# A change to a kernel

A Trainium2 kernel in Tile for eight cores. Each change is traced through the code before it is run; then its result is given, and at the end why.

## The inputs

From the reference program:

~~~python
kernel_name = 'mk_conv_preact_d1_conv_nhwc768_r2_8650c2'
_drawn_inputs = setup_float32
def setup_float32(seed: int=0):
    np.random.seed(seed)
    _w = jnp.asarray
    def _rec_inputs():
        import jax
        import jax.numpy as jnp
        _gk = jax.random.key(0)
        x = -0.0002221 + 1 * jax.random.normal(jax.random.fold_in(_gk, 1), (8, 32, 32, 384), jnp.float32)
        return x
    x = _rec_inputs()
    def _L0_conv_setup():
        import jax, jax.numpy as jnp
        import numpy as np
        DIM = 384
        NUM_BLOCKS = 4
        BLOCK = DIM // NUM_BLOCKS
        SCALE = 0.02
        def _block_mul(t, w):
            return jnp.einsum('...bd,bdk->...bk', t, w)
        key = jax.random.key(0)
        ks = jax.random.split(key, 7)
        x = jax.random.normal(ks[0], (8, 32, 32, DIM), dtype=jnp.float32)
        w1 = SCALE * jax.random.normal(ks[1], (2, NUM_BLOCKS, BLOCK, BLOCK), dtype=jnp.float32)
        b1 = SCALE * jax.random.normal(ks[2], (2, NUM_BLOCKS, BLOCK), dtype=jnp.float32)
        w2 = SCALE * jax.random.normal(ks[3], (2, NUM_BLOCKS, BLOCK, BLOCK), dtype=jnp.float32)
        b2 = SCALE * jax.random.normal(ks[4], (2, NUM_BLOCKS, BLOCK), dtype=jnp.float32)
        lim = 1.0 / np.sqrt(DIM)
        bias_w = jax.random.uniform(ks[5], (DIM, DIM), minval=-lim, maxval=lim, dtype=jnp.float32)
        bias_b = jax.random.uniform(ks[6], (DIM,), minval=-lim, maxval=lim, dtype=jnp.float32)
        return {'x': x, 'w1': w1, 'b1': b1, 'w2': w2, 'b2': b2, 'bias_w': bias_w, 'bias_b': bias_b}
    _L0_conv_all = _L0_conv_setup()
    _L0_conv_in = {k: v for k, v in _L0_conv_all.items() if k in ('w1', 'b1', 'w2', 'b2', 'bias_w', 'bias_b')}
    del _L0_conv_all
    return {'x': x, 'L0_conv_w1': _L0_conv_in['w1'], 'L0_conv_b1': _L0_conv_in['b1'], 'L0_conv_w2': _L0_conv_in['w2'], 'L0_conv_b2': _L0_conv_in['b2'], 'L0_conv_bias_w': _L0_conv_in['bias_w'], 'L0_conv_bias_b': _L0_conv_in['bias_b']}
def setup_float32(seed=0):
    import zlib
    import numpy as np
    out = dict(_drawn_inputs(seed))
    spreads = {}
    factors = {'L0_conv_b1': 8.0}
    for name, (base, spread) in spreads.items():
        noise = np.random.default_rng([zlib.crc32(name.encode()), seed]).standard_normal(out[name].shape)
        drawn = base * np.exp(spread * noise) if base else spread * noise
        out[name] = jnp.asarray(drawn.astype(out[name].dtype))
    for name, factor in factors.items():
        out[name] = (out[name] * factor).astype(out[name].dtype)
    return out
def setup_inputs():
    return {k: jnp.asarray(v).astype(jnp.bfloat16) for k, v in setup_float32(0).items()}
~~~

## The kernel

This version passes the check below.

~~~python
import numpy as np
import ml_dtypes
from concourse import mybir, bass
from concourse.libnrt import PhysicalAddress, get_dma_mask_from_physical, logical_to_physical_core_id
BF = mybir.dt.bfloat16
F32 = mybir.dt.float32
AF = mybir.ActivationFunctionType
ALU = mybir.AluOpType
def input_shard_spec():
    return {"x": (("core_a", "core_b", "hbm"), None, None, None)}
def _tables():
    th = 2 * np.pi / 32
    n = np.arange(32)
    D = np.zeros((4, 32, 16, 4, 2))
    for h4 in range(4):
        for k in range(16):
            D[h4, :, k, h4, 0] = np.cos(th * k * n)
            D[h4, :, k, h4, 1] = -np.sin(th * k * n)
        D[h4, :, 0, h4, 1] = np.cos(np.pi * n)
    D = D.reshape(128, 128)
    I = np.eye(128)
    C = np.cos(th * np.outer(n, n))
    S = np.sin(th * np.outer(n, n))
    G3 = np.zeros((2, 32, 2, 2, 2, 32))
    for k in range(2):
        G3[k, :, 0, 0, k] = C / 32
        G3[k, :, 0, 1, k] = -S / 32
        G3[k, :, 1, 0, k] = S / 32
        G3[k, :, 1, 1, k] = C / 32
    G32 = np.tile(G3[0][:, :, :, 0].reshape(32, 128), (4, 1))
    G3 = G3.reshape(2, 8, 4, 256).transpose(1, 0, 2, 3)
    G3 = np.tile(G3.reshape(64, 256), (2, 1))
    C5 = C.reshape(32, 4, 2, 4) / 32
    S5 = S.reshape(32, 4, 2, 4) / 32
    HA = np.zeros((2, 2, 32, 2, 2, 4, 2, 2, 4, 2))
    for k in range(2):
        for w in range(2):
            HA[k, w, :, k, 0, :, :, w, :, 0] = C5
            HA[k, w, :, k, 1, :, :, w, :, 0] = -S5
            HA[k, w, :, k, 0, :, :, w, :, 1] = S5
            HA[k, w, :, k, 1, :, :, w, :, 1] = C5
    H0 = HA[:, :, :, 0].copy()
    H0[0, 0, :, :, :, :, 0, :, 1] = 0
    HA = HA.reshape(128, 512)
    H0 = H0.reshape(128, 256)
    H16 = np.zeros((128, 4, 2, 2, 4, 2))
    H16[0:32, :, :, 0, :, 1] = C5
    H16[32:64, :, :, 0, :, 1] = -S5
    H16[65, :, :, 0, :, 0] = 1.0
    HB = np.zeros((128, 2, 2, 4, 2))
    HB[64, 0, :, 0, 1] = 1.0
    HB[66, 0, :, 0, 0] = 1.0
    H16[66, 0, 0, :, 0, 0] = 1.0
    H16[66, 0, 0, 0, 0, 1] = 1.0
    H16[64, 0, 0, 1, 0, 1] = 1.0
    H16 = H16.reshape(128, 128)
    HB = HB.reshape(128, 32)
    ind = np.zeros((128, 2, 8, 2, 4))
    ind[::32, :, 0, :, 0] = 32.0
    ind = ind.reshape(128, 128)
    ind16 = np.zeros((128, 32))
    ind16[::32, 0] = 32.0
    W7 = np.zeros((4, 2, 2, 4, 2, 2, 2, 4, 32))
    for p in range(8):
        for kk in range(2):
            kw = 2 * p + kk
            re = (1.0 if kw == 0 else 2.0) * np.cos(th * kw * n)
            im = np.cos(np.pi * n) if kw == 0 else -2.0 * np.sin(th * kw * n)
            for h4 in range(4):
                for e in range(2):
                    W7[p % 4, e, kk, h4, 0, p // 4, e, h4] = re
                    W7[p % 4, e, kk, h4, 1, p // 4, e, h4] = im
    W7 = W7.reshape(128, 512)
    g = np.arange(128) // 4
    A = (g[:, None] == g[None, :]) / 12288.0
    bf = lambda a: np.ascontiguousarray(a).astype(ml_dtypes.bfloat16)
    return (bf(np.concatenate([D, I], 1)),
            bf(np.concatenate([G3, G32, ind, ind16], 1)),
            bf(np.concatenate([HA, H0, H16, HB, W7], 1)), A.astype(np.float32))
def kernel(tc, ins, outs):
    nc = tc.nc
    x = ins["x"]
    out = outs[0]
    tA, tB, tC, tM = _tables()
    dA = nc.inline_tensor(tA, name="tab_a")
    dB = nc.inline_tensor(tB, name="tab_b")
    dC = nc.inline_tensor(tC, name="tab_c")
    dM = nc.inline_tensor(tM, name="tab_m")
    xv = x.rearrange("b h w c -> (b h w) c").rearrange("(t p) c -> p t c", p=128)
    ov = out.rearrange("b h w c -> (b h w) c").rearrange("(r t p) c -> r p t c", p=128, r=8)
    E = mybir.EngineType
    with tc.sbuf_pool(name="sb", bufs=1) as pool, tc.psum_pool(name="ps", bufs=2) as pp:
        def ps(tag):
            return pp.tile([128, 2, 512], F32, name="ps" + tag, tag=tag)
        xs = pool.tile([128, 8, 388], BF, name="xs")
        ta = pool.tile([128, 256], BF, name="ta")
        tb = pool.tile([128, 544], BF, name="tb")
        tcc = pool.tile([128, 1440], BF, name="tcc")
        mm = pool.tile([128, 128], F32, name="mm")
        w1r = pool.tile([128, 2, 3, 96], BF, name="w1r")
        w2i = pool.tile([128, 3, 96], BF, name="w2i")
        w2n = pool.tile([96, 2, 4, 96], BF, name="w2n")
        w4 = pool.tile([128, 2, 3, 192], BF, name="w4")
        bwn = pool.tile([128, 3, 384], BF, name="bwn")
        b1t = pool.tile([128, 2, 96], BF, name="b1t")
        b2i = pool.tile([128, 384], BF, name="b2i")
        b2c = pool.tile([96, 4], BF, name="b2c")
        eps = pool.tile([128, 1], F32, name="eps")
        scr = pool.tile([128, 2], F32, name="scr")
        wrm = pool.tile([128, 128], BF, name="wrm")
        T24 = pool.tile([128, 4, 96], BF, name="T24")
        gat = pool.tile([128, 8, 8, 384], BF, name="gat")
        osb = pool.tile([128, 8, 384], BF, name="osb")
        Dm = ta[:, 0:128]
        Id = ta[:, 128:256]
        G3 = tb[:, 0:256].rearrange("p (i n) -> p i n", i=2)
        G32 = tb[:, 256:384].rearrange("p (i n) -> p i n", i=2)
        IND = tb[:, 384:512]
        IND16 = tb[:, 512:544]
        HA = tcc[:, 0:512].rearrange("p (k i t m) -> p k i t m", k=2, i=2, t=4)
        H0 = tcc[:, 512:768].rearrange("p (i t m) -> p i t m", i=2, t=4)
        H16 = tcc[:, 768:896].rearrange("p (t m) -> p t m", t=4)
        HB = tcc[:, 896:928]
        W7 = tcc[:, 928:1440].rearrange("p (q e m) -> p q e m", q=2, e=2)
        nc.vector.memset(wrm[:], 0.0)
        nc.vector.memset(eps[:], 1e-5)
        nc.vector.memset(scr[:], 1.0)
        nc.vector.memset(xs[:, :, 384:388], 1.0)
        nc.gpsimd.memset(T24[:], 0.0)
        nc.scalar.activation(out=scr[:, 1:2], in_=scr[:, 0:1], func=AF.Sqrt)
        nc.sync.dma_start(out=ta[:], in_=dA[:, :])
        nc.scalar.dma_start(out=xs[:, 0:2, 0:384], in_=xv[:, 0:2])
        nc.sync.dma_start(out=xs[:, 2:4, 0:384], in_=xv[:, 2:4])
        nc.scalar.dma_start(out=xs[:, 4:6, 0:384], in_=xv[:, 4:6])
        nc.sync.dma_start(out=xs[:, 6:8, 0:384], in_=xv[:, 6:8])
        nc.sync.dma_start(out=w2n[:], in_=ins["L0_conv_w2"].rearrange("r b d k -> d r b k"))
        nc.sync.dma_start(out=mm[:], in_=dM[:, :])
        w1v = ins["L0_conv_w1"].rearrange("r b (i j) k -> (b i) r (j k)", j=3)
        w2v = ins["L0_conv_w2"].rearrange("r b (i j) k -> (b i) r j k", j=3)
        nc.sync.dma_start(out=w1r[:].rearrange("p r j k -> p r (j k)"), in_=w1v)
        nc.sync.dma_start(out=bwn[:], in_=ins["L0_conv_bias_w"].rearrange("(s p) c -> p s c", p=128))
        b2 = ins["L0_conv_b2"]
        nc.sync.dma_start(out=b2c[:], in_=b2[0].rearrange("b k -> k b"))
        T24f = T24[:].rearrange("p b k -> p (b k)")
        nc.sync.dma_start(out=b2i[64:65, :], in_=b2[1:2].rearrange("r b k -> r (b k)"))
        nc.sync.dma_start(out=T24f[66:67], in_=b2[0:1].rearrange("r b k -> r (b k)"))
        nc.sync.dma_start(out=tb[:], in_=dB[:, :])
        nc.sync.dma_start(out=b1t[0:128:32, :, :], in_=ins["L0_conv_b1"].rearrange("r b k -> b r k"))
        nc.sync.dma_start(out=w2i[:], in_=w2v[:, 1])
        nc.sync.dma_start(out=w4[:, 0, :, 0:96], in_=w2v[:, 0])
        nc.sync.dma_start(out=T24f[65:66],
                          in_=ins["L0_conv_bias_b"].rearrange("(o c) -> o c", o=1))
        nc.sync.dma_start(out=tcc[:], in_=dC[:, :])
        Y = pool.tile([128, 3, 1024], BF, name="Y")
        Yz = pool.tile([128, 3, 128], BF, name="Yz")
        Y16 = pool.tile([128, 3, 32], BF, name="Y16")
        Yr = Y[:].rearrange("p j (a g w h r) -> p j a g w h r", a=8, g=8, w=2, h=4)
        YW = Y[:].rearrange("p j (a g e) -> p (j a) g e", a=8, g=8)
        w1s = pool.tile([128, 2, 3, 192], BF, name="w1s")
        w2T = pool.tile([96, 2, 4, 96], BF, name="w2T")
        bwT = pool.tile([128, 3, 384], BF, name="bwT")
        bwS = pool.tile([128, 3, 384], BF, name="bwS")
        P = [pool.tile([128, 2, 2, 4, 96], BF, name=f"P{g}") for g in range(2)]
        P4 = pool.tile([128, 2, 96], BF, name="P4")
        R = [pool.tile([128, 3, 2, 4, 32], BF, name=f"R{t}") for t in range(4)]
        R4 = pool.tile([128, 3, 2, 32], BF, name="R4")
        T2 = [pool.tile([128, 2, 2, 4, 96], BF, name=f"T2{g}") for g in range(2)]
        U = [pool.tile([128, 2, 384], BF, name=f"U{t}") for t in range(4)]
        st = pool.tile([128, 2], F32, name="st")
        junk = pool.tile([128, 128], F32, name="junk")
        nm = pool.tile([128, 1], F32, name="nm")
        nm32 = pool.tile([128, 1], F32, name="nm32")
        nv = pool.tile([128, 1], F32, name="nv")
        sd = pool.tile([128, 1], F32, name="sd")
        rs = pool.tile([128, 1], F32, name="rs")
        mms = nc.tensor.matmul
        v, s = nc.vector, nc.scalar
        TT = [(1, 2), (3, 0)]
        with tc.manual_schedule(engines={E.PE, E.Activation, E.DVE}):
            gram = ps("b")
            for i in range(24):
                mms(gram[:, 1, 0:128], wrm[:], wrm[:], start=True, stop=True)
            for t2 in range(4):
                pt = ps("aaba"[t2])
                for tt in range(2):
                    t = 2 * t2 + tt
                    for j in range(3):
                        lw = xs[:, t, j:j + 382:3]
                        mms(pt[:, tt, j * 128:(j + 1) * 128], lw, Dm, start=True, stop=True)
                        mms(gram[:, 0, 0:129], lw, xs[:, t, j:j + 385:3], start=(t == 0 and j == 0), stop=(t == 7 and j == 2))
                for tt in range(2):
                    t = 2 * t2 + tt
                    src = pt[:, tt, 0:384].rearrange("p (a e) -> p a e", e=16)
                    dst = YW[:, :, t]
                    if tt == 0:
                        s.copy(out=dst, in_=src)
                    else:
                        v.tensor_copy(out=dst, in_=src)
            pw = ps("b")
            for r in range(2):
                for b in range(4):
                    mms(pw[0:96, r, b * 96:(b + 1) * 96], w2n[:, r, b], Id[0:96, 0:96], start=True, stop=True)
            s.mul(out=st[:, 0:1], in_=gram[:, 0, 128:129], mul=-1.0)
            v.tensor_tensor_reduce(out=junk[:], in0=gram[:, 0, 0:128], in1=Id, scale=1.0, scalar=0.0,
                                   op0=ALU.mult, op1=ALU.add, accum_out=st[:, 1:2])
            s.copy(out=w2T[:, 0], in_=pw[0:96, 0, 0:384].rearrange("p (b k) -> p b k", b=4))
            v.tensor_copy(out=w2T[:, 1], in_=pw[0:96, 1, 0:384].rearrange("p (b k) -> p b k", b=4))
            mms(gram[:, 1, 0:2], mm[:], st[:], start=True, stop=True)
            v.tensor_scalar(out=nv[:], in0=gram[:, 1, 0:1], scalar1=gram[:, 1, 0:1], scalar2=gram[:, 1, 1:2],
                            op0=ALU.mult, op1=ALU.subtract)
            v.tensor_scalar(out=nm32[:], in0=gram[:, 1, 0:1], scalar1=32.0, scalar2=None, op0=ALU.mult)
            s.activation(out=sd[:], in_=nv[:], func=AF.Sqrt, scale=-1.0, bias=eps[:])
            v.reciprocal(out=rs[:], in_=sd[:])
            s.mul(out=w1s[:, 1, :, 96:192], in_=w1r[:, 0], mul=rs[:])
            v.tensor_scalar(out=w1s[:, 0].rearrange("p j (r k) -> p r j k", r=2), in0=w1r[:], scalar1=rs[:],
                            scalar2=None, op0=ALU.mult)
            v.tensor_scalar(out=w1s[:, 1, :, 0:96], in0=w1r[:, 1], scalar1=rs[:], scalar2=-1.0,
                            op0=ALU.mult, op1=ALU.mult)
            v.tensor_scalar(out=Yr[:, :, 0, :, 0, :, 0], in0=Yr[:, :, 0, :, 0, :, 0], scalar1=nm32[:], scalar2=None,
                            op0=ALU.add)
            nc.gpsimd.tensor_copy(out=Y16[:].rearrange("p j (g h) -> p j g h", g=8), in_=Yr[:, :, 0, :, 0, :, 1])
            nc.gpsimd.tensor_copy(out=Yz[:], in_=Y[:, :, 1:256:2])
            nc.gpsimd.memset(Yz[:].rearrange("p j (a g w h) -> p j a g w h", a=2, g=8, w=2)[:, :, 0, :, 0, :], 0.0)
            pw2 = ps("a")
            for r in range(2):
                for j in range(3):
                    for b in range(4):
                        mms(pw2[32 * b:32 * b + 32, r, j * 96:(j + 1) * 96], w2T[:, r, b, j:j + 94:3], w2n[:, 1, b],
                            start=True, stop=True)
            s.copy(out=w4[:, 0, :, 96:192], in_=pw2[:, 0, 0:288].rearrange("p (j k) -> p j k", j=3))
            nc.gpsimd.tensor_scalar(out=w4[:, 1, :, 0:96], in0=w2i[:], scalar1=-1.0, scalar2=None, op0=ALU.mult)
            v.scalar_tensor_tensor(out=w4[:, 1, :, 96:192], in0=pw2[:, 1, 0:288].rearrange("p (j k) -> p j k", j=3),
                                   scalar=-1.0, in1=w4[:, 0, :, 0:96], op0=ALU.mult, op1=ALU.add)
            def bias_weights():
                for half in range(2):
                    pb = ps("b")
                    if half == 1:
                        for b in range(4):
                            mms(pb[64:65, 1, b * 96:(b + 1) * 96], b2c[:, b:b + 1], w2n[:, 1, b], start=True, stop=True)
                    for j in ((0, 1) if half == 0 else (2,)):
                        for sc in range(3):
                            mms(pb[:, j % 2, sc * 128:(sc + 1) * 128], bwn[:, sc, j:j + 382:3], Id, start=True, stop=True)
                    if half == 0:
                        s.copy(out=bwT[:, 0:2], in_=pb[:, 0:2, 0:384])
                    else:
                        v.tensor_copy(out=bwT[:, 2], in_=pb[:, 0, 0:384])
                        v.tensor_tensor(out=T24f[64:65], in0=pb[64:65, 1, 0:384], in1=b2i[64:65], op=ALU.add)
                nc.gpsimd.tensor_scalar(out=bwS[:], in0=bwT[:], scalar1=rs[:], scalar2=1.0 / 32, op0=ALU.mult, op1=ALU.mult)
            def evac(dst, src, eng):
                if eng == 0:
                    s.copy(out=dst, in_=src)
                else:
                    v.tensor_copy(out=dst, in_=src)
            def S2(g):
                pr = [ps("ab"[g]), ps("ab"[g])]
                if g == 0:
                    for r in range(2):
                        for step in range(4):
                            for b in range(4):
                                lo, hi = 32 * b, 32 * b + 32
                                o = pr[0][lo:hi, r, 384:480]
                                if step == 0:
                                    mms(o, IND16[lo:lo + 1, :], b1t[lo:lo + 1, r], start=True, stop=False,
                                        tile_position=(lo, lo))
                                else:
                                    mms(o, Y16[lo:hi, step - 1, :], w1s[lo:hi, 0, step - 1, 96 * r:96 * r + 96],
                                        start=False, stop=(step == 3), tile_position=(lo, lo))
                for i, t in enumerate(TT[g]):
                    for step in range(7):
                        for b in range(4):
                            o = pr[b // 2][:, b % 2, 192 * i:192 * i + 192]
                            lo, hi = 32 * b, 32 * b + 32
                            if step == 0:
                                mms(o, IND[lo:lo + 1, :], b1t[lo:lo + 1].rearrange("p r k -> p (r k)"),
                                    start=True, stop=False, tile_position=(lo, 0))
                                continue
                            ri, j = (step - 1) // 3, (step - 1) % 3
                            lw = Yz[lo:hi, j] if (t == 0 and ri) else Y[lo:hi, j, 256 * t + ri:256 * t + 256:2]
                            mms(o, lw, w1s[lo:hi, ri, j], start=False, stop=(step == 6), tile_position=(lo, 0))
                for k in range(2):
                    evac(P[g][:, :, :, 2 * k:2 * k + 2].rearrange("p t r b k -> p b (t r) k"),
                         pr[k][:, :, 0:384].rearrange("p b (a k) -> p b a k", a=4), k)
                if g == 0:
                    evac(P4[:], pr[0][:, :, 384:480], 0)
            def S3(g):
                pr = [ps("ab"[g]), ps("ab"[g])]
                if g == 1:
                    for j in range(3):
                        for ri in range(2):
                            for b in range(4):
                                lo, hi = 32 * b, 32 * b + 32
                                o = pr[0][lo:hi, j // 2, 384 + 64 * (j % 2):448 + 64 * (j % 2)]
                                mms(o, P4[lo:hi, ri, j:j + 94:3],
                                    G32[lo:hi, ri],
                                    start=(ri == 0), stop=(ri == 1), tile_position=(lo, lo))
                for i in range(2):
                    for j in range(3):
                        for ri in range(2):
                            for k in range(2):
                                lo, hi = 64 * k, 64 * k + 64
                                mms(pr[i][:, k, j * 128:(j + 1) * 128],
                                    P[g][lo:hi, i, ri].rearrange("p b k -> p (b k)")[:, j:j + 382:3], G3[lo:hi, ri],
                                    start=(ri == 0), stop=(ri == 1), tile_position=(lo, 0))
                if g == 1:
                    s.activation(out=R4[:, 0:2].rearrange("p j r n -> p (j r n)"), in_=pr[0][:, 0, 384:512], func=AF.Relu)
                    s.activation(out=R4[:, 2].rearrange("p r n -> p (r n)"), in_=pr[0][:, 1, 384:448], func=AF.Relu)
                for i, t in enumerate(TT[g]):
                    src = pr[i][:, :, 0:384].rearrange("p k (a n) -> p k a n", a=6)
                    dst = R[t][:].rearrange("p j r (k w) n -> p k (j r) (w n)", k=2)
                    if i == 0:
                        s.activation(out=dst, in_=src, func=AF.Relu)
                    else:
                        v.tensor_scalar(out=dst, in0=src, scalar1=0.0, scalar2=None, op0=ALU.max)
            def S4(g):
                pr = [ps("ab"[g]), ps("ab"[g])]
                if g == 1:
                    for r in range(2):
                        for j in range(3):
                            for ri in range(2):
                                for b in range(4):
                                    lo, hi = 32 * b, 32 * b + 32
                                    mms(pr[b // 2][32 * r:32 * r + 32, b % 2, 384:480], R4[lo:hi, j, ri],
                                        w4[lo:hi, ri, j, 96 * r:96 * r + 96], start=(j == 0 and ri == 0),
                                        stop=(j == 2 and ri == 1), tile_position=(lo, 32 * r))
                for i, t in enumerate(TT[g]):
                    for j in range(3):
                        for ri in range(2):
                            for b in range(4):
                                lo, hi = 32 * b, 32 * b + 32
                                mms(pr[b // 2][:, b % 2, 192 * i:192 * i + 192], R[t][lo:hi, j, ri].rearrange("p g k -> p (g k)"),
                                    w4[lo:hi, ri, j], start=(j == 0 and ri == 0), stop=(j == 2 and ri == 1),
                                    tile_position=(lo, 0))
                if g == 1:
                    for k in range(2):
                        evac(T24[0:64, 2 * k:2 * k + 2], pr[k][0:64, :, 384:480], k)
                for k in range(2):
                    evac(T2[g][:, :, :, 2 * k:2 * k + 2].rearrange("p t r b k -> p b (t r) k"),
                         pr[k][:, :, 0:384].rearrange("p b (a k) -> p b a k", a=4), k)
            def bias(TP, q, pu):
                for j in range(3):
                    for i in range(4):
                        o = 128 * (4 * q + i) + 32 * TP
                        mms(pu[32 * i:32 * i + 32, q, 0:384], Y[:, j, o:o + 32], bwS[:, j], start=(j == 0), stop=False,
                            tile_position=(0, 32 * i))
            def S5(TP, q, pu):
                if TP == 0 or q == 0:
                    for i in range(4):
                        if q == 0 and i == 0 or TP == 0:
                            mms(pu[32 * i:32 * i + 32, q, 0:384], H16[:, TP] if q == 0 and i == 0 else HB, T24f,
                                start=False, stop=False, tile_position=(0, 32 * i))
                for ri in range(2):
                    for i in range(4):
                        p = 4 * q + i
                        t, k = p // 2, p % 2
                        g = 0 if t in TT[0] else 1
                        mms(pu[32 * i:32 * i + 32, q, 0:384], H0[:, ri, TP] if p == 0 else HA[:, k, ri, TP],
                            T2[g][:, TT[g].index(t), ri].rearrange("p b k -> p (b k)"),
                            start=False, stop=(ri == 1), tile_position=(0, 32 * i))
                evac(U[TP][:, q], pu[:, q, 0:384], q)
            def S7(TP):
                po = ps("b")
                for e in range(2):
                    for q in range(2):
                        mms(po[:, e, 0:384], W7[:, q, e], U[TP][:, q], start=(q == 0), stop=(q == 1))
                for e in range(2):
                    v.tensor_tensor(out=osb[:, 2 * TP + e], in0=po[:, e, 0:384], in1=xs[:, 2 * TP + e, 0:384], op=ALU.add)
            bias_weights()
            S2(0)
            S2(1)
            S3(0)
            S3(1)
            S4(0)
            S4(1)
            pu = [ps("a")]
            bias(0, 0, pu[0])
            bias(0, 1, pu[0])
            S5(0, 0, pu[0])
            S5(0, 1, pu[0])
            for TP in range(4):
                if TP < 3:
                    pu.append(ps("a"))
                    bias(TP + 1, 0, pu[TP + 1])
                S7(TP)
                if TP < 3:
                    bias(TP + 1, 1, pu[TP + 1])
                    S5(TP + 1, 0, pu[TP + 1])
                    S5(TP + 1, 1, pu[TP + 1])
        with tc.collective(replica_groups=[list(range(8))], shared_outs=[gat[:]], sems=8) as cc:
            for arm in tc.SwitchCoreId([E.Pool, E.SP]):
                rank = arm.logical % 8
                node = arm.node_id_4
                phys = lambda lg: logical_to_physical_core_id(lg, node, trn_type="TRN2")
                root = phys(arm.logical - rank)
                if rank:
                    dst = PhysicalAddress.from_phys(root, node_id=node)
                    mask = get_dma_mask_from_physical(arm.pa.phys, root)
                    for T in range(8):
                        cc.remote_dma(gat[:, T, rank], osb[:, T], remote_sem=cc.sems[T],
                                      pid=dst.pnc, routing_id=dst.rid, dma_engine_mask=mask)
                else:
                    cc.wait_entry_barrier(synchronizes=[gat[:]])
                    inc = sum(bin(get_dma_mask_from_physical(phys(arm.logical + r), root)).count("1") for r in range(1, 8))
                    for T in range(8):
                        nc.sync.dma_start(out=ov[0][:, T], in_=osb[:, T])
                        if T % 2:
                            for T1 in (T - 1, T):
                                cc.wait_inc(cc.sems[T1], inc, acquire=[gat[:, T1]])
                                nc.sync.dma_start(out=ov[1:8, :, T1].rearrange("r p c -> p r c"), in_=gat[:, T1, 1:8])
~~~

## The check

Each version is built for the chip and then run in the instruction-level simulator with its race detector on. The run must end, and the outputs must be finite and agree with the reference within bounds. A version can fail by a data race, a semaphore race, a deadlock, NaN or inf, wrong values, a read of memory that it has not written, or a refusal by the build. The simulator fills memory that was never written with NaN and refuses most reads of bytes that still belong to an earlier tile. Tile gives a tile its slot at its first write; tiles of one tag take their slots in the order in which the code first writes them, while other ready work may be reordered; a deadlock over slots is found when the kernel is built.

## Change 1, to the kernel above

~~~diff
--- before.py
+++ after.py
@@ -55,11 +55,11 @@
     H16[64, 0, 0, 1, 0, 1] = 1.0
     H16 = H16.reshape(128, 128)
     HB = HB.reshape(128, 32)
-    ind = np.zeros((128, 2, 8, 2, 4))
-    ind[::32, :, 0, :, 0] = 32.0
-    ind = ind.reshape(128, 128)
-    ind16 = np.zeros((128, 32))
-    ind16[::32, 0] = 32.0
+    ind = np.zeros((4, 8, 8, 2, 4, 2))
+    ind[:, :, 0, :, 0, 0] = 32.0
+    ind16 = np.zeros((4, 32))
+    ind16[:, 0] = 32.0
+    ind = np.concatenate([ind.reshape(1, 4096), ind16.reshape(1, 128)], 1)
     W7 = np.zeros((4, 2, 2, 4, 2, 2, 2, 4, 32))
     for p in range(8):
         for kk in range(2):
@@ -71,42 +71,45 @@
                     W7[p % 4, e, kk, h4, 0, p // 4, e, h4] = re
                     W7[p % 4, e, kk, h4, 1, p // 4, e, h4] = im
     W7 = W7.reshape(128, 512)
-    g = np.arange(128) // 4
+    g = np.arange(96) // 12
     A = (g[:, None] == g[None, :]) / 12288.0
     bf = lambda a: np.ascontiguousarray(a).astype(ml_dtypes.bfloat16)
     return (bf(np.concatenate([D, I], 1)),
-            bf(np.concatenate([G3, G32, ind, ind16], 1)),
-            bf(np.concatenate([HA, H0, H16, HB, W7], 1)), A.astype(np.float32))
+            bf(np.concatenate([G3, G32], 1)),
+            bf(np.concatenate([HA, H0, H16, HB, W7], 1)), A.astype(np.float32), bf(ind))
 def kernel(tc, ins, outs):
     nc = tc.nc
     x = ins["x"]
     out = outs[0]
-    tA, tB, tC, tM = _tables()
+    tA, tB, tC, tM, tI = _tables()
     dA = nc.inline_tensor(tA, name="tab_a")
     dB = nc.inline_tensor(tB, name="tab_b")
     dC = nc.inline_tensor(tC, name="tab_c")
     dM = nc.inline_tensor(tM, name="tab_m")
+    dI = nc.inline_tensor(tI, name="tab_i")
     xv = x.rearrange("b h w c -> (b h w) c").rearrange("(t p) c -> p t c", p=128)
     ov = out.rearrange("b h w c -> (b h w) c").rearrange("(r t p) c -> r p t c", p=128, r=8)
     E = mybir.EngineType
     with tc.sbuf_pool(name="sb", bufs=1) as pool, tc.psum_pool(name="ps", bufs=2) as pp:
         def ps(tag):
             return pp.tile([128, 2, 512], F32, name="ps" + tag, tag=tag)
-        xs = pool.tile([128, 8, 388], BF, name="xs")
+        xs = pool.tile([128, 8, 384], BF, name="xs")
         ta = pool.tile([128, 256], BF, name="ta")
-        tb = pool.tile([128, 544], BF, name="tb")
+        tb = pool.tile([128, 384], BF, name="tb")
         tcc = pool.tile([128, 1440], BF, name="tcc")
-        mm = pool.tile([128, 128], F32, name="mm")
-        w1r = pool.tile([128, 2, 3, 96], BF, name="w1r")
+        mm = pool.tile([96, 96], F32, name="mm")
+        xsq = pool.tile([128, 8, 384], BF, name="xsq")
+        w1n = pool.tile([96, 2, 4, 96], BF, name="w1n")
+        w1m = pool.tile([96, 4, 2, 96], BF, name="w1m")
         w2i = pool.tile([128, 3, 96], BF, name="w2i")
         w2n = pool.tile([96, 2, 4, 96], BF, name="w2n")
         w4 = pool.tile([128, 2, 3, 192], BF, name="w4")
         bwn = pool.tile([128, 3, 384], BF, name="bwn")
-        b1t = pool.tile([128, 2, 96], BF, name="b1t")
         b2i = pool.tile([128, 384], BF, name="b2i")
         b2c = pool.tile([96, 4], BF, name="b2c")
         eps = pool.tile([128, 1], F32, name="eps")
         scr = pool.tile([128, 2], F32, name="scr")
+        ones = pool.tile([128, 1], BF, name="ones")
         wrm = pool.tile([128, 128], BF, name="wrm")
         T24 = pool.tile([128, 4, 96], BF, name="T24")
         gat = pool.tile([128, 8, 8, 384], BF, name="gat")
@@ -115,8 +118,6 @@
         Id = ta[:, 128:256]
         G3 = tb[:, 0:256].rearrange("p (i n) -> p i n", i=2)
         G32 = tb[:, 256:384].rearrange("p (i n) -> p i n", i=2)
-        IND = tb[:, 384:512]
-        IND16 = tb[:, 512:544]
         HA = tcc[:, 0:512].rearrange("p (k i t m) -> p k i t m", k=2, i=2, t=4)
         H0 = tcc[:, 512:768].rearrange("p (i t m) -> p i t m", i=2, t=4)
         H16 = tcc[:, 768:896].rearrange("p (t m) -> p t m", t=4)
@@ -125,19 +126,30 @@
         nc.vector.memset(wrm[:], 0.0)
         nc.vector.memset(eps[:], 1e-5)
         nc.vector.memset(scr[:], 1.0)
-        nc.vector.memset(xs[:, :, 384:388], 1.0)
+        nc.vector.memset(ones[:], 1.0)
         nc.gpsimd.memset(T24[:], 0.0)
         nc.scalar.activation(out=scr[:, 1:2], in_=scr[:, 0:1], func=AF.Sqrt)
+        Y = pool.tile([97, 4, 1024], BF, name="Y")
+        Yz = pool.tile([96, 4, 128], BF, name="Yz")
+        Y16 = pool.tile([97, 4, 32], BF, name="Y16")
+        Yr = Y[0:96].rearrange("p j (a g w h r) -> p j a g w h r", a=8, g=8, w=2, h=4)
+        YW = Y[0:96].rearrange("p j (a g e) -> p (j a) g e", a=8, g=8)
+        w1s = pool.tile([97, 4, 2, 192], BF, name="w1s")
         nc.sync.dma_start(out=ta[:], in_=dA[:, :])
         nc.scalar.dma_start(out=xs[:, 0:2, 0:384], in_=xv[:, 0:2])
         nc.sync.dma_start(out=xs[:, 2:4, 0:384], in_=xv[:, 2:4])
         nc.scalar.dma_start(out=xs[:, 4:6, 0:384], in_=xv[:, 4:6])
         nc.sync.dma_start(out=xs[:, 6:8, 0:384], in_=xv[:, 6:8])
+        w1 = ins["L0_conv_w1"]
+        nc.sync.dma_start(out=w1n[:], in_=w1.rearrange("r b d k -> d r b k"))
+        nc.sync.dma_start(out=mm[:], in_=dM[:, :])
         nc.sync.dma_start(out=w2n[:], in_=ins["L0_conv_w2"].rearrange("r b d k -> d r b k"))
-        nc.sync.dma_start(out=mm[:], in_=dM[:, :])
-        w1v = ins["L0_conv_w1"].rearrange("r b (i j) k -> (b i) r (j k)", j=3)
+        nc.sync.dma_start(out=w1m[:, :, 1, :], in_=w1[0].rearrange("b d k -> d b k"))
+        nc.sync.dma_start(out=Y[96:97].rearrange("p j n -> p (j n)"), in_=dI[:, 0:4096])
+        nc.sync.dma_start(out=Y16[96:97].rearrange("p j n -> p (j n)"), in_=dI[:, 4096:4224])
+        for r in range(2):
+            nc.sync.dma_start(out=w1s[96:97, :, 0, 96 * r:96 * r + 96], in_=ins["L0_conv_b1"][r:r + 1])
         w2v = ins["L0_conv_w2"].rearrange("r b (i j) k -> (b i) r j k", j=3)
-        nc.sync.dma_start(out=w1r[:].rearrange("p r j k -> p r (j k)"), in_=w1v)
         nc.sync.dma_start(out=bwn[:], in_=ins["L0_conv_bias_w"].rearrange("(s p) c -> p s c", p=128))
         b2 = ins["L0_conv_b2"]
         nc.sync.dma_start(out=b2c[:], in_=b2[0].rearrange("b k -> k b"))
@@ -145,138 +157,140 @@
         nc.sync.dma_start(out=b2i[64:65, :], in_=b2[1:2].rearrange("r b k -> r (b k)"))
         nc.sync.dma_start(out=T24f[66:67], in_=b2[0:1].rearrange("r b k -> r (b k)"))
         nc.sync.dma_start(out=tb[:], in_=dB[:, :])
-        nc.sync.dma_start(out=b1t[0:128:32, :, :], in_=ins["L0_conv_b1"].rearrange("r b k -> b r k"))
         nc.sync.dma_start(out=w2i[:], in_=w2v[:, 1])
         nc.sync.dma_start(out=w4[:, 0, :, 0:96], in_=w2v[:, 0])
         nc.sync.dma_start(out=T24f[65:66],
                           in_=ins["L0_conv_bias_b"].rearrange("(o c) -> o c", o=1))
         nc.sync.dma_start(out=tcc[:], in_=dC[:, :])
-        Y = pool.tile([128, 3, 1024], BF, name="Y")
-        Yz = pool.tile([128, 3, 128], BF, name="Yz")
-        Y16 = pool.tile([128, 3, 32], BF, name="Y16")
-        Yr = Y[:].rearrange("p j (a g w h r) -> p j a g w h r", a=8, g=8, w=2, h=4)
-        YW = Y[:].rearrange("p j (a g e) -> p (j a) g e", a=8, g=8)
-        w1s = pool.tile([128, 2, 3, 192], BF, name="w1s")
         w2T = pool.tile([96, 2, 4, 96], BF, name="w2T")
-        bwT = pool.tile([128, 3, 384], BF, name="bwT")
-        bwS = pool.tile([128, 3, 384], BF, name="bwS")
+        bwS = pool.tile([96, 4, 384], BF, name="bwS")
         P = [pool.tile([128, 2, 2, 4, 96], BF, name=f"P{g}") for g in range(2)]
         P4 = pool.tile([128, 2, 96], BF, name="P4")
         R = [pool.tile([128, 3, 2, 4, 32], BF, name=f"R{t}") for t in range(4)]
         R4 = pool.tile([128, 3, 2, 32], BF, name="R4")
         T2 = [pool.tile([128, 2, 2, 4, 96], BF, name=f"T2{g}") for g in range(2)]
         U = [pool.tile([128, 2, 384], BF, name=f"U{t}") for t in range(4)]
-        st = pool.tile([128, 2], F32, name="st")
-        junk = pool.tile([128, 128], F32, name="junk")
-        nm = pool.tile([128, 1], F32, name="nm")
-        nm32 = pool.tile([128, 1], F32, name="nm32")
-        nv = pool.tile([128, 1], F32, name="nv")
-        sd = pool.tile([128, 1], F32, name="sd")
-        rs = pool.tile([128, 1], F32, name="rs")
+        dcs = pool.tile([96, 4, 32], F32, name="dcs")
+        st = pool.tile([96, 8], F32, name="st")
+        nm32 = pool.tile([96, 4], F32, name="nm32")
+        m2 = pool.tile([96, 4], F32, name="m2")
+        nv = pool.tile([96, 4], F32, name="nv")
+        sd = pool.tile([96, 4], F32, name="sd")
+        rs = pool.tile([96, 4], F32, name="rs")
+        sm = pool.tile([96, 8], F32, name="sm")
+        rs32 = pool.tile([96, 4], F32, name="rs32")
         mms = nc.tensor.matmul
         v, s = nc.vector, nc.scalar
         TT = [(1, 2), (3, 0)]
         with tc.manual_schedule(engines={E.PE, E.Activation, E.DVE}):
-            gram = ps("b")
-            for i in range(24):
-                mms(gram[:, 1, 0:128], wrm[:], wrm[:], start=True, stop=True)
-            for t2 in range(4):
-                pt = ps("aaba"[t2])
-                for tt in range(2):
-                    t = 2 * t2 + tt
-                    for j in range(3):
-                        lw = xs[:, t, j:j + 382:3]
-                        mms(pt[:, tt, j * 128:(j + 1) * 128], lw, Dm, start=True, stop=True)
-                        mms(gram[:, 0, 0:129], lw, xs[:, t, j:j + 385:3], start=(t == 0 and j == 0), stop=(t == 7 and j == 2))
-                for tt in range(2):
-                    t = 2 * t2 + tt
-                    src = pt[:, tt, 0:384].rearrange("p (a e) -> p a e", e=16)
-                    dst = YW[:, :, t]
-                    if tt == 0:
-                        s.copy(out=dst, in_=src)
-                    else:
-                        v.tensor_copy(out=dst, in_=src)
-            pw = ps("b")
-            for r in range(2):
-                for b in range(4):
-                    mms(pw[0:96, r, b * 96:(b + 1) * 96], w2n[:, r, b], Id[0:96, 0:96], start=True, stop=True)
-            s.mul(out=st[:, 0:1], in_=gram[:, 0, 128:129], mul=-1.0)
-            v.tensor_tensor_reduce(out=junk[:], in0=gram[:, 0, 0:128], in1=Id, scale=1.0, scalar=0.0,
-                                   op0=ALU.mult, op1=ALU.add, accum_out=st[:, 1:2])
-            s.copy(out=w2T[:, 0], in_=pw[0:96, 0, 0:384].rearrange("p (b k) -> p b k", b=4))
-            v.tensor_copy(out=w2T[:, 1], in_=pw[0:96, 1, 0:384].rearrange("p (b k) -> p b k", b=4))
-            mms(gram[:, 1, 0:2], mm[:], st[:], start=True, stop=True)
-            v.tensor_scalar(out=nv[:], in0=gram[:, 1, 0:1], scalar1=gram[:, 1, 0:1], scalar2=gram[:, 1, 1:2],
-                            op0=ALU.mult, op1=ALU.subtract)
-            v.tensor_scalar(out=nm32[:], in0=gram[:, 1, 0:1], scalar1=32.0, scalar2=None, op0=ALU.mult)
-            s.activation(out=sd[:], in_=nv[:], func=AF.Sqrt, scale=-1.0, bias=eps[:])
-            v.reciprocal(out=rs[:], in_=sd[:])
-            s.mul(out=w1s[:, 1, :, 96:192], in_=w1r[:, 0], mul=rs[:])
-            v.tensor_scalar(out=w1s[:, 0].rearrange("p j (r k) -> p r j k", r=2), in0=w1r[:], scalar1=rs[:],
-                            scalar2=None, op0=ALU.mult)
-            v.tensor_scalar(out=w1s[:, 1, :, 0:96], in0=w1r[:, 1], scalar1=rs[:], scalar2=-1.0,
-                            op0=ALU.mult, op1=ALU.mult)
-            v.tensor_scalar(out=Yr[:, :, 0, :, 0, :, 0], in0=Yr[:, :, 0, :, 0, :, 0], scalar1=nm32[:], scalar2=None,
-                            op0=ALU.add)
-            nc.gpsimd.tensor_copy(out=Y16[:].rearrange("p j (g h) -> p j g h", g=8), in_=Yr[:, :, 0, :, 0, :, 1])
-            nc.gpsimd.tensor_copy(out=Yz[:], in_=Y[:, :, 1:256:2])
-            nc.gpsimd.memset(Yz[:].rearrange("p j (a g w h) -> p j a g w h", a=2, g=8, w=2)[:, :, 0, :, 0, :], 0.0)
-            pw2 = ps("a")
-            for r in range(2):
-                for j in range(3):
-                    for b in range(4):
-                        mms(pw2[32 * b:32 * b + 32, r, j * 96:(j + 1) * 96], w2T[:, r, b, j:j + 94:3], w2n[:, 1, b],
-                            start=True, stop=True)
-            s.copy(out=w4[:, 0, :, 96:192], in_=pw2[:, 0, 0:288].rearrange("p (j k) -> p j k", j=3))
-            nc.gpsimd.tensor_scalar(out=w4[:, 1, :, 0:96], in0=w2i[:], scalar1=-1.0, scalar2=None, op0=ALU.mult)
-            v.scalar_tensor_tensor(out=w4[:, 1, :, 96:192], in0=pw2[:, 1, 0:288].rearrange("p (j k) -> p j k", j=3),
-                                   scalar=-1.0, in1=w4[:, 0, :, 0:96], op0=ALU.mult, op1=ALU.add)
-            def bias_weights():
-                for half in range(2):
-                    pb = ps("b")
-                    if half == 1:
-                        for b in range(4):
-                            mms(pb[64:65, 1, b * 96:(b + 1) * 96], b2c[:, b:b + 1], w2n[:, 1, b], start=True, stop=True)
-                    for j in ((0, 1) if half == 0 else (2,)):
-                        for sc in range(3):
-                            mms(pb[:, j % 2, sc * 128:(sc + 1) * 128], bwn[:, sc, j:j + 382:3], Id, start=True, stop=True)
-                    if half == 0:
-                        s.copy(out=bwT[:, 0:2], in_=pb[:, 0:2, 0:384])
-                    else:
-                        v.tensor_copy(out=bwT[:, 2], in_=pb[:, 0, 0:384])
-                        v.tensor_tensor(out=T24f[64:65], in0=pb[64:65, 1, 0:384], in1=b2i[64:65], op=ALU.add)
-                nc.gpsimd.tensor_scalar(out=bwS[:], in0=bwT[:], scalar1=rs[:], scalar2=1.0 / 32, op0=ALU.mult, op1=ALU.mult)
             def evac(dst, src, eng):
                 if eng == 0:
                     s.copy(out=dst, in_=src)
                 else:
                     v.tensor_copy(out=dst, in_=src)
+            SQ = "pvpapvpa"
+            sp = ps("b")
+            for i in range(24):
+                mms(sp[:, 1, 0:128], wrm[:], wrm[:], start=True, stop=True)
+            mms(sp[0:96, 0, 0:4], wrm[:, 0:96], wrm[:, 0:4], start=True, stop=False)
+            pts = []
+            for t2 in range(4):
+                pt = ps("aaba"[t2])
+                for tt in range(2):
+                    t = 2 * t2 + tt
+                    for b in range(4):
+                        mms(pt[0:96, tt, b * 128:(b + 1) * 128], xs[:, t, 96 * b:96 * b + 96], Dm, start=True, stop=True)
+                for tt in range(2):
+                    t = 2 * t2 + tt
+                    if SQ[t] == "a":
+                        s.activation(out=xsq[:, t], in_=xs[:, t], func=AF.Square)
+                    elif SQ[t] == "v":
+                        v.tensor_tensor(out=xsq[:, t], in0=xs[:, t], in1=xs[:, t], op=ALU.mult)
+                    else:
+                        nc.gpsimd.tensor_tensor(out=xsq[:, t], in0=xs[:, t], in1=xs[:, t], op=ALU.mult)
+                for tt in range(2):
+                    t = 2 * t2 + tt
+                    dsrc = pt[0:96, tt].rearrange("p (b n) -> p b n", b=4)[:, :, 0:8:2]
+                    src = pt[0:96, tt].rearrange("p (a e) -> p a e", e=16)
+                    evac(dcs[:, :, 4 * t:4 * t + 4], dsrc, tt)
+                    if t2 < 3:
+                        evac(YW[:, :, t], src, tt)
+                    else:
+                        pts.append((YW[:, :, t], src, tt))
+            for t in range(8):
+                for b in range(4):
+                    mms(sp[0:96, 0, b:b + 1], xsq[:, t, 96 * b:96 * b + 96], ones[:], start=False, stop=(t == 7 and b == 3))
+            pw = ps("a")
+            for r in range(2):
+                for b in range(4):
+                    mms(pw[0:96, r, b * 96:(b + 1) * 96], w2n[:, r, b], Id[0:96, 0:96], start=True, stop=True)
+            nc.gpsimd.tensor_scalar(out=w1m[:, :, 0], in0=w1n[:, 1], scalar1=-1.0, scalar2=None, op0=ALU.mult)
+            v.tensor_reduce(out=st[:, 0:4], in_=dcs[:], axis=mybir.AxisListType.X, op=ALU.add)
+            s.copy(out=st[:, 4:8], in_=sp[0:96, 0, 0:4])
+            evac(*pts[0])
+            evac(*pts[1])
+            for b in range(4):
+                mms(sp[64:65, 1, 8 + b * 96:8 + (b + 1) * 96], b2c[:, b:b + 1], w2n[:, 1, b], start=True, stop=True)
+            mms(sp[0:96, 1, 0:8], mm[:], st[:], start=True, stop=True)
+            s.copy(out=w2T[:, 0], in_=pw[0:96, 0, 0:384].rearrange("p (b k) -> p b k", b=4))
+            v.tensor_copy(out=sm[:], in_=sp[0:96, 1, 0:8])
+            v.tensor_tensor(out=m2[:], in0=sm[:, 0:4], in1=sm[:, 0:4], op=ALU.mult)
+            v.tensor_tensor(out=nv[:], in0=m2[:], in1=sm[:, 4:8], op=ALU.subtract)
+            s.activation(out=sd[:], in_=nv[:], func=AF.Sqrt, scale=-1.0, bias=eps[0:96])
+            v.tensor_scalar(out=nm32[:], in0=sm[:, 0:4], scalar1=-32.0, scalar2=None, op0=ALU.mult)
+            v.reciprocal(out=rs[:], in_=sd[:])
+            for b in range(4):
+                d0 = w1s[0:96, b, 0].rearrange("p (r k) -> p r k", r=2)
+                d1 = w1s[0:96, b, 1].rearrange("p (r k) -> p r k", r=2)
+                if b < 3:
+                    v.tensor_scalar(out=d0, in0=w1n[:, :, b], scalar1=rs[:, b:b + 1], scalar2=None, op0=ALU.mult)
+                    (v.tensor_scalar(out=d1, in0=w1m[:, b], scalar1=rs[:, b:b + 1], scalar2=None, op0=ALU.mult) if b % 2 == 0
+                     else s.mul(out=d1, in_=w1m[:, b], mul=rs[:, b:b + 1]))
+                else:
+                    s.mul(out=d0, in_=w1n[:, :, b], mul=rs[:, b:b + 1])
+                    s.mul(out=d1, in_=w1m[:, b], mul=rs[:, b:b + 1])
+            v.tensor_scalar(out=rs32[:], in0=rs[:], scalar1=1.0 / 32, scalar2=None, op0=ALU.mult)
+            nc.gpsimd.tensor_copy(out=Y16[0:96].rearrange("p j (g h) -> p j g h", g=8), in_=Yr[:, :, 0, :, 0, :, 1])
+            nc.gpsimd.tensor_copy(out=Yz[:], in_=Y[0:96, :, 1:256:2])
+            nc.gpsimd.memset(Yz[:].rearrange("p j (a g w h) -> p j a g w h", a=2, g=8, w=2)[:, :, 0, :, 0, :], 0.0)
+            for b in range(4):
+                nc.gpsimd.tensor_scalar(out=Yr[:, b, 0, :, 0, :, 0], in0=Yr[:, b, 0, :, 0, :, 0], scalar1=nm32[:, b:b + 1],
+                                        scalar2=None, op0=ALU.add)
+            nc.gpsimd.tensor_scalar(out=w4[:, 1, :, 0:96], in0=w2i[:], scalar1=-1.0, scalar2=None, op0=ALU.mult)
+            v.tensor_copy(out=w2T[:, 1], in_=pw[0:96, 1, 0:384].rearrange("p (b k) -> p b k", b=4))
+            v.tensor_tensor(out=T24f[64:65], in0=sp[64:65, 1, 8:392], in1=b2i[64:65], op=ALU.add)
+            def w2_combine():
+                pw2 = ps("b")
+                for r in range(2):
+                    for j in range(3):
+                        for b in range(4):
+                            mms(pw2[32 * b:32 * b + 32, r, j * 96:(j + 1) * 96], w2T[:, r, b, j:j + 94:3], w2n[:, 1, b],
+                                start=True, stop=True)
+                s.copy(out=w4[:, 0, :, 96:192], in_=pw2[:, 0, 0:288].rearrange("p (j k) -> p j k", j=3))
+                v.scalar_tensor_tensor(out=w4[:, 1, :, 96:192], in0=pw2[:, 1, 0:288].rearrange("p (j k) -> p j k", j=3),
+                                       scalar=-1.0, in1=w4[:, 0, :, 0:96], op0=ALU.mult, op1=ALU.add)
+            def bias_weights(h):
+                pb = ps("b")
+                for b in (2 * h, 2 * h + 1):
+                    for sc in range(3):
+                        mms(pb[0:96, b % 2, sc * 128:(sc + 1) * 128], bwn[:, sc, 96 * b:96 * b + 96], Id, start=True, stop=True)
+                s.mul(out=bwS[:, 2 * h], in_=pb[0:96, 0, 0:384], mul=rs32[:, 2 * h:2 * h + 1])
+                v.tensor_scalar(out=bwS[:, 2 * h + 1], in0=pb[0:96, 1, 0:384], scalar1=rs32[:, 2 * h + 1:2 * h + 2],
+                                scalar2=None, op0=ALU.mult)
             def S2(g):
                 pr = [ps("ab"[g]), ps("ab"[g])]
                 if g == 0:
                     for r in range(2):
-                        for step in range(4):
-                            for b in range(4):
-                                lo, hi = 32 * b, 32 * b + 32
-                                o = pr[0][lo:hi, r, 384:480]
-                                if step == 0:
-                                    mms(o, IND16[lo:lo + 1, :], b1t[lo:lo + 1, r], start=True, stop=False,
-                                        tile_position=(lo, lo))
-                                else:
-                                    mms(o, Y16[lo:hi, step - 1, :], w1s[lo:hi, 0, step - 1, 96 * r:96 * r + 96],
-                                        start=False, stop=(step == 3), tile_position=(lo, lo))
-                for i, t in enumerate(TT[g]):
-                    for step in range(7):
                         for b in range(4):
-                            o = pr[b // 2][:, b % 2, 192 * i:192 * i + 192]
                             lo, hi = 32 * b, 32 * b + 32
-                            if step == 0:
-                                mms(o, IND[lo:lo + 1, :], b1t[lo:lo + 1].rearrange("p r k -> p (r k)"),
-                                    start=True, stop=False, tile_position=(lo, 0))
-                                continue
-                            ri, j = (step - 1) // 3, (step - 1) % 3
-                            lw = Yz[lo:hi, j] if (t == 0 and ri) else Y[lo:hi, j, 256 * t + ri:256 * t + 256:2]
-                            mms(o, lw, w1s[lo:hi, ri, j], start=False, stop=(step == 6), tile_position=(lo, 0))
+                            mms(pr[0][lo:hi, r, 384:480], Y16[:, b], w1s[:, b, 0, 96 * r:96 * r + 96], start=True, stop=True,
+                                tile_position=(0, lo))
+                for b in range(4):
+                    for i, t in enumerate(TT[g]):
+                        o = pr[b // 2][:, b % 2, 192 * i:192 * i + 192]
+                        mms(o, Y[:, b, 256 * t:256 * t + 256:2], w1s[:, b, 0], start=True, stop=False)
+                        mms(o, Yz[:, b] if t == 0 else Y[0:96, b, 256 * t + 1:256 * t + 256:2], w1s[0:96, b, 1],
+                            start=False, stop=True)
                 for k in range(2):
                     evac(P[g][:, :, :, 2 * k:2 * k + 2].rearrange("p t r b k -> p b (t r) k"),
                          pr[k][:, :, 0:384].rearrange("p b (a k) -> p b a k", a=4), k)
@@ -337,10 +351,10 @@
                     evac(T2[g][:, :, :, 2 * k:2 * k + 2].rearrange("p t r b k -> p b (t r) k"),
                          pr[k][:, :, 0:384].rearrange("p b (a k) -> p b a k", a=4), k)
             def bias(TP, q, pu):
-                for j in range(3):
+                for b in range(4):
                     for i in range(4):
                         o = 128 * (4 * q + i) + 32 * TP
-                        mms(pu[32 * i:32 * i + 32, q, 0:384], Y[:, j, o:o + 32], bwS[:, j], start=(j == 0), stop=False,
+                        mms(pu[32 * i:32 * i + 32, q, 0:384], Y[0:96, b, o:o + 32], bwS[:, b], start=(b == 0), stop=False,
                             tile_position=(0, 32 * i))
             def S5(TP, q, pu):
                 if TP == 0 or q == 0:
@@ -356,7 +370,9 @@
                         mms(pu[32 * i:32 * i + 32, q, 0:384], H0[:, ri, TP] if p == 0 else HA[:, k, ri, TP],
                             T2[g][:, TT[g].index(t), ri].rearrange("p b k -> p (b k)"),
                             start=False, stop=(ri == 1), tile_position=(0, 32 * i))
-                evac(U[TP][:, q], pu[:, q, 0:384], q)
+            def evU(TP, pu):
+                for q in range(2):
+                    evac(U[TP][:, q], pu[:, q, 0:384], q)
             def S7(TP):
                 po = ps("b")
                 for e in range(2):
@@ -364,8 +380,10 @@
                         mms(po[:, e, 0:384], W7[:, q, e], U[TP][:, q], start=(q == 0), stop=(q == 1))
                 for e in range(2):
                     v.tensor_tensor(out=osb[:, 2 * TP + e], in0=po[:, e, 0:384], in1=xs[:, 2 * TP + e, 0:384], op=ALU.add)
-            bias_weights()
+            w2_combine()
+            bias_weights(0)
             S2(0)
+            bias_weights(1)
             S2(1)
             S3(0)
             S3(1)
@@ -376,6 +394,7 @@
             bias(0, 1, pu[0])
             S5(0, 0, pu[0])
             S5(0, 1, pu[0])
+            evU(0, pu[0])
             for TP in range(4):
                 if TP < 3:
                     pu.append(ps("a"))
@@ -385,6 +404,7 @@
                     bias(TP + 1, 1, pu[TP + 1])
                     S5(TP + 1, 0, pu[TP + 1])
                     S5(TP + 1, 1, pu[TP + 1])
+                    evU(TP + 1, pu[TP + 1])
         with tc.collective(replica_groups=[list(range(8))], shared_outs=[gat[:]], sems=8) as cc:
             for arm in tc.SwitchCoreId([E.Pool, E.SP]):
                 rank = arm.logical % 8
~~~

### Trace

1. Hunks in order.
   - `_tables`: `ind` becomes one 1×4224 row returned as a fifth table, `A` becomes 96×96, and `tab_b` drops to 384 columns.
   - Tiles: `xs` loses its ones columns. `xsq`, `w1n`, `w1m`, `ones`, `dcs`, `sm`, `rs32` are new. `Y`, `Y16`, `w1s` get 97 partitions and four blocks. `w1r`, `b1t`, `bwT` go.
   - DMAs: row 96 of `Y`, `Y16`, `w1s`, plus `w1n` and `w1m`.
   - Statistics: `gram` gives way to `sp` (tag b) and squares. `pw` moves to tag a, and `pw2` to tag b inside `w2_combine`.
   - `S2`, `bias` and `bias_weights` work by block. `evU` moves the evacuation behind both `S5` calls.

2. Row 96. `ind` is (4,8,8,2,4,2), which is 4096 elements; `ind16` adds 128, so `dI[:, 0:4096]` and `dI[:, 4096:4224]` cover the row. A block of `Y` is a,g,w,h,r = 8·8·2·4·2 = 1024. The value 32 sits at g=0, h=0, r=0 for every a and w, the same places the old `ind[::32, :, 0, :, 0]` marked. `ind16[:, 0]` keeps column 0. The bias row comes from `w1s[96:97, :, 0, 96 * r:96 * r + 96]`, [1,4,96] against `b1[r:r + 1]`, also [1,4,96].

3. Is row 96 read where nothing wrote it? `w1s[96, :, 1]` is never written. The imaginary matmul reads `w1s[0:96, b, 1]` with `Yz[:, b]` (96 partitions) or `Y[0:96, ...]`. Only `w1s[:, b, 0]` is read at 97, and both of its halves come by DMA. The question closes on the `0:96` slices.

4. First transform. `xs[:, t, 96*b:96*b+96]` against `Dm` gives [96,128] at columns 128b; b=3 ends at 512, one full bank. The source `(a e)` is 32×16, and `YW[:, :, t]` is (4·8)×16. For t=0 and t=7 the g index is t, as before. Tiles t2=0,1,2 are evacuated at once; t2=3 goes through `pts`, evacuated before any `Yr` or `Y16` reader in the code.

5. Statistics. Columns `0:8:2` of each block are k=0 real for four rows: the sum over w. `dcs[:, :, 4*t:4*t+4]` fills 32 entries over t=0..7, and the reduce over X gives the channel sum. Partition p of block b is channel 96b+p, so group p//12 matches channel//12, the old p//4 with three channels each. The divisor is 12·1024 = 12288. Then `sm[:, 0:4]` is +mean, `nm32` multiplies by -32, and `nv` is mean² − E[x²], negated by `scale=-1.0`. The signs agree with the old code, which started from −mean. Squares rounded to bf16 and averaged over 12288 values leave a small error.

6. Do the written bits hold for `sp[0:96, 0, b:b+1]`? The zero matmul `wrm[:, 0:96], wrm[:, 0:4]` has `start=True`, writes zeros to columns 0..3 and sets their bits. Every later `start=True` in `sp` is in bank 1: 24 warm-ups before, the b2c products and the `mm` product after. The Trainium skill's PSUM page limits a clear to one bank and the written quadrants, so bank 0's 32 accumulations add to zero. In bank 1 the `mm` product writes columns 0:8, while row 64's products lie in 8:392 and finish earlier; clearing bits leaves their data. N=384 from column 8 ends at 392, within the bank.

7. Weights. `w1m[:, :, 0]` is −w1[1] and `w1m[:, :, 1]` is w1[0], so `d1` as (r,k) is (−imag, real), the old layout of `w1s[:, 1]`. `d0` from `w1n[:, :, b]` is (real, imag). For b=0,2 DVE writes d1, for b=1 ACT; for b=3 ACT writes both. All four blocks are filled.

8. DC and Nyquist on GpSimd. `Yr[:, b, 0, :, 0, :, 0]` is [96,8,4] with a [96,1] fp32 scalar. `Y16` copies r=1, `Yz` copies odd elements, and the addition touches even ones, so the new order of copy before add changes nothing. All operands are SBUF; no PSUM reaches GpSimd.

9. `S2`. For g=0, `Y16[:, b]` (K=97, M=32) writes `pr[0][32b:32b+32, r, 384:480]` at tile position (0,32b), matching the output's start partition. Each is a single complete group. Main groups run b, then i: two matmuls, started and stopped consecutively, so the second i's clear of the bank meets no open group. Output columns 192i..192i+192 and the (a,g,w,h) row order are unchanged, so `P` and `P4` keep their meaning.

10. Bias weights. `bwn[:, sc, 96*b:96*b+96]` with `Id` gives the transpose [96,128] at 128·sc. b=0,1 use banks 0,1 of the first `pb`; b=2,3 the second. Scaling by `rs32` gives rs/32. `bias` starts at b==0 per quadrant and leaves the group open for `S5`, whose last ri stops it. K=96 on both operands.

11. Can slots deadlock? Tag a: pt0, pt1, pt3, pw, then S2(0)'s two. pt3 takes pt0's slot after evacuations on ACT and DVE that need only PE and DMA. pw takes pt1's, also evacuated earlier. S2(0) needs pt3 (`evac(*pts[0])`, `evac(*pts[1])`) and pw (both w2T copies); all precede it in ACT and DVE order. Tag b: sp, pt2, pw2, pb, pb, S2(1)'s two. The last reader of sp is the `T24f[64:65]` addition, issued before `w2_combine`'s evacuations; pw2's readers precede S2(0)'s. No wait points backwards.

12. In-order engines. PE's square products wait for `xsq` from ACT, DVE and GpSimd, which need only `xs`. The `mm` product waits on `st`, whose ACT copy waits on square products earlier on PE. DVE's reduce waits on t=6,7 `dcs` evacuations ahead of it. No cycle.

13. Moved tail. `evU` reads both banks after both `S5` calls; `S7(TP)` reads `U[TP]` filled by then. `osb` still adds `xs[..., 0:384]`, now the tile's full width. The collective is untouched, so its waits are as before. SBUF growth is a few KiB per partition beside `gat`'s 48 KiB.

14. Weighing. Nothing found fails. The riskiest access is the 97-partition contraction with row 96, closed by the three row DMAs and the `w1s[:, b, 0]`-only use. A remaining doubt is builder acceptance of K=97 or K=96 with explicit tile positions, where the Trainium skill's pages give no rule against it. The version is expected to pass.

Verdict before the run: it passes the check (chance of passing: 83 in 100).

### Result

The version passed the check.

## Why change 1 passed

A near version read memory that it had not written, or went out of bounds:

~~~text
concourse.bass_interp.WorkerFailure: Worker process crashed during simulation: 1 (exit code 1), 2 (exit code 1), 3 (exit code 1), 4 (exit code 1), 5 (exit code 1), 6 (exit code 1), 7 (exit code 1), 8 (exit code 1)
Worker 1 raised RuntimeError: Attempt to read data for sbuf tensor w1m_107 (id: 13) accessed memory that's partially uninitialized
(The other workers' errors are in this exception's `raised`, and on stderr.)
~~~

From that version to this one:

~~~diff
--- before.py
+++ after.py
@@ -225,4 +225,5 @@
                 for b in range(4):
                     mms(pw[0:96, r, b * 96:(b + 1) * 96], w2n[:, r, b], Id[0:96, 0:96], start=True, stop=True)
+            nc.gpsimd.tensor_scalar(out=w1m[:, :, 0], in0=w1n[:, 1], scalar1=-1.0, scalar2=None, op0=ALU.mult)
             v.tensor_reduce(out=st[:, 0:4], in_=dcs[:], axis=mybir.AxisListType.X, op=ALU.add)
             s.copy(out=st[:, 4:8], in_=sp[0:96, 0, 0:4])
@@ -250,5 +251,4 @@
                     s.mul(out=d1, in_=w1m[:, b], mul=rs[:, b:b + 1])
             v.tensor_scalar(out=rs32[:], in0=rs[:], scalar1=1.0 / 32, scalar2=None, op0=ALU.mult)
-            nc.gpsimd.tensor_scalar(out=w1m[:, :, 0], in0=w1n[:, 1], scalar1=-1.0, scalar2=None, op0=ALU.mult)
             nc.gpsimd.tensor_copy(out=Y16[0:96].rearrange("p j (g h) -> p j g h", g=8), in_=Yr[:, :, 0, :, 0, :, 1])
             nc.gpsimd.tensor_copy(out=Yz[:], in_=Y[0:96, :, 1:256:2])
~~~

The place most easily broken is the negated half of `w1m`. The tile has two writers, one for each half: the DMA into `w1m[:, :, 1, :]` and the GpSimd instruction `nc.gpsimd.tensor_scalar(out=w1m[:, :, 0], in0=w1n[:, 1], scalar1=-1.0, ...)`. Its readers are the `d1` instructions of the `for b in range(4)` loop, which take `w1m[:, b]`, both halves.

In this version the GpSimd write is traced right after the `pw` matmuls, ahead of that loop. Dependencies are tracked from the access history, so each `d1` read on DVE or ACT finds an earlier write to depend on and waits for GpSimd.

In the near version the same line stood after the loop, behind `rs32`. The reads in code order then had only the DMA before them; the later write could only be ordered after them. Half the bytes read were unwritten, which fits the message: the read of `w1m_107` "accessed memory that's partially uninitialized". The moved line is the only difference between the two versions. The deciding rule, that a read waits only for writes traced before it, comes from the code's order and Tile's tracking; the message shows its effect, a read of `w1m` before all of it was written.

Row 96 is also safe: three kinds of row DMA write it, and `w1s[0:96, b, 1]` skips the unwritten part.

On a chip. No chip run of this version is shown, and a pass in the simulator leaves that open.

The trace in hindsight. The forecast was right. Step 7 came nearest to the deciding line: it gives what `w1m[:, :, 0]` holds, but not that its GpSimd write precedes the `d1` loop. Step 3 asked the unwritten-memory question for row 96 only, and step 14 named row 96 as the riskiest access, so the place that broke in the near version was never put as a question.

One step is false. Step 14 says "the three row DMAs"; there are four: one into `Y`, one into `Y16`, and two into `w1s` from `for r in range(2)`.

The pass settles step 14's doubt: the build accepted contractions of 97 and 96 rows with explicit tile positions.

To carry over. When a weight is prepared in halves by different engines, check for each half that its write stands in the code before the first instruction reading the whole, since Tile orders a read only behind writes traced earlier.
